# A change to a kernel

A Trainium2 kernel in raw Bass. Each change is traced through the code before it is run; then its result is given, and at the end why.

## The inputs

From the reference program:

~~~python
kernel_name = 'mk_metaformer_d2_conv_nchw512_r4_cc1b7e'
~~~

The reference program's inputs, by name, type and shape:

~~~text
x: float32 [2, 128, 64, 64]
L0_conv_w1: float32 [128, 1, 64, 1]
L0_conv_w2: float32 [128, 1, 1, 64]
L0_conv_g1: float32 [128]
L0_conv_b1: float32 [128]
L0_conv_g2: float32 [128]
L0_conv_b2: float32 [128]
L0_conv_lw1: float32 [256, 128]
L0_conv_lb1: float32 [256]
L0_conv_lw2: float32 [128, 256]
L0_conv_lb2: float32 [128]
L0_ffn_Wr: float32 [8, 128]
L0_ffn_br: float32 [8]
L0_ffn_W1: float32 [8, 128, 512]
L0_ffn_b1: float32 [8, 512]
L0_ffn_W2: float32 [8, 512, 128]
L0_ffn_b2: float32 [8, 128]
L1_conv_w1: float32 [8, 128]
L1_conv_b1: float32 [8]
L1_conv_w2: float32 [128, 8]
L1_conv_b2: float32 [128]
L1_ffn_gate_w: float32 [128, 8]
L1_ffn_gate_b: float32 [8]
L1_ffn_w1: float32 [8, 128, 512]
L1_ffn_b1: float32 [8, 512]
L1_ffn_w2: float32 [8, 512, 128]
L1_ffn_b2: float32 [8, 128]
~~~

## The kernel

This version passes the check below. Parts that the changes do not touch are left out, as marked.

~~~python
from contextlib import ExitStack, contextmanager
import numpy as np
import concourse.bass as bass
from concourse import mybir
ALU = mybir.AluOpType
ACT = mybir.ActivationFunctionType
AX = mybir.AxisListType
F32 = mybir.dt.float32
BF16 = mybir.dt.bfloat16
I32 = mybir.dt.int32
U32 = mybir.dt.uint32
P = 128
IMAGES, SIDE = 2, 64
TOKENS = SIDE * SIDE
BLOCKS = TOKENS // P
GROUP = 4
GROUPS = BLOCKS // GROUP
EXPERTS, CHOICES, HIDDEN = 8, 2, 512
CHUNKS = HIDDEN // P
PAIRS = CHOICES * TOKENS
SLOTS = 256
HALVES = SLOTS // P
TILES = (PAIRS - EXPERTS) // SLOTS + EXPERTS
EMPTY = 2 * PAIRS
RING = 4
KERNELS = 7
UNITS = 4
BIAS = CHUNKS + 1
PEEL = 7
AHEAD = 4
# ... lines 31 to 42 stand in the diff
    def __init__(self, sem=None, eng=None, start=0):
        self.sem, self.eng, self.n, self.x = sem, eng, start, None
    def value(self, back=0):
        n = self.n - back
        return n if self.x is None else self.x + n
    def step(self, ins=None):
        self.n += 1
        if ins is not None:
            ins.then_inc(self.sem, 1)
    def wait(self, back=0):
        self.eng.wait_ge(self.sem, self.value(back))
# ... lines 54 to 63 left out
class Tile:
    def __init__(self, unit, j, i=None):
        self.s, self.i = unit * TILES + j, i
        run = next(r for r in RUNS if unit in r)
        self.first, self.last = run[0] * TILES, (run[-1] + 1) * TILES - 1
        self.loop_unit, self.loop_at = unit, j
    def at(self, d=0):
# ... lines 71 to 118 left out
def build(nc, x, L0_conv_w1, L0_conv_w2, L0_conv_g1, L0_conv_b1, L0_conv_g2, L0_conv_b2, L0_conv_lw1, L0_conv_lb1,
# ... lines 120 to 122 left out
    with ExitStack() as ctx:
        def sb(name, shape, dt=F32):
            return ctx.enter_context(nc.sbuf_tensor(name, shape, dt))
        def ps(name, shape, dt=F32):
            return ctx.enter_context(nc.psum_tensor(name, shape, dt))
        def sem(name):
            return ctx.enter_context(nc.semaphore(name))
        xn_rows = [nc.dram_tensor(f"xn_rows{u}", [TOKENS, P], F32).ap() for u in range(UNITS)]
        y_rows = [nc.dram_tensor(f"y_rows{u}", [PAIRS, P], F32).ap() for u in range(UNITS)]
# ... lines 132 to 137 stand in the diff
        before = sb("before", [P, P], BF16)
        lane = sb("lane", [P, P, BLOCKS], BF16)
        block_no = sb("block_no", [P, TILES * HALVES, BLOCKS], BF16)
        tile_no = sb("tile_no", [P, TILES])
        expert_no = sb("expert_no", [P, EXPERTS])
# ... lines 143 to 147 left out
        conv_w = sb("conv_w", [P, 2, SIDE])
# ... lines 149 to 157 left out
        bias = [sb(f"bias{l}", [P, BIAS, EXPERTS]) for l in range(2)]
# ... lines 159 to 165 left out
        mix_b2 = sb("mix_b2", [P, 1])
        stats = sb("stats", [P, BLOCKS, 6])
# ... lines 168 to 173 stand in the diff
        dots = sb("dots", [P, IMAGES])
        gates = sb("gates", [P, 5, IMAGES])
# ... lines 176 to 189 left out
        n_tiles = sb("n_tiles", [P, 4, EXPERTS])
# ... lines 191 to 198 left out
        lines = shared[:, 12 * P:14 * P].rearrange("p (k b s) -> p k b s", k=2, b=IMAGES)
        hot_block = sb("hot_block", [P, 2, TILES * HALVES, BLOCKS], BF16)
        place_b = sb("place_b", [P, 2, BLOCKS], BF16)
        tile_cmp = sb("tile_cmp", [P, TILES, EXPERTS])
        tile_e = sb("tile_e", [P, TILES])
        rows_f = sb("rows_f", [P, 2, TILES * HALVES])
        bias_mul = sb("bias_mul", [P, TILES, EXPERTS])
# ... lines 206 to 211 stand in the diff
        mix_hot = sb("mix_hot", [P, 3, KERNELS])
        g_slot = sb("g_slot", [P, RING, HALVES], U32)
        s_slot = sb("s_slot", [P, RING, HALVES], U32)
        b_slot = sb("b_slot", [P, 2, BIAS])
# ... lines 216 to 226 left out
        turn_ps = ps("turn_ps", [P, 2, 512])
        acc_ps = ps("acc_ps", [P, 512])
        s_par = sem("params_loaded")
        s_x = [[sem(f"image{b}_part{q}_loaded") for q in range(2)] for b in range(IMAGES)]
        s_const = sem("constants_made")
        s_own = sem("vector_steps")
        s_bias = sem("bias_slot_set")
        s_turned = sem("turn_bank_filled")
        s_freed = [sem(f"turn_bank{i}_freed") for i in range(2)]
        s_acc = sem("acc_bank_filled")
        s_acc_free = sem("acc_bank_freed")
        s_ready = sem("vector_result_for_tensor")
        s_ln = sem("normalised_group_for_tensor")
# ... lines 240 to 248 stand in the diff
        s_gath = [sem(f"gathered{i}") for i in range(RING)]
        s_w = [sem(f"weights_loaded{i}") for i in range(RING)]
# ... lines 251 to 256 left out
        s_yr_ps = sem("out_rows_turned")
        s_yr_sb = sem("out_rows_copied")
# ... lines 259 to 265 stand in the diff
        W2 = [L0_ffn_W2, L1_ffn_w2]
        small = [
            (conv_w[:, 0, :], L0_conv_w1.rearrange("c a h b -> c (a h b)")),
            (conv_w[:, 1, :], L0_conv_w2.rearrange("c a b w -> c (a b w)")),
# ... lines 270 to 287 left out
            (mix_w1[:, :], L1_conv_w1),
            (mix_w2[:, :], L1_conv_w2),
# ... lines 290 to 296 stand in the diff
            def load_weights(t, d):
                unit, at = t.at(d)
                layer, i = divmod(unit, IMAGES)
                if t.old(d - RING):
                    sp.wait_ge(s_y_ps, t.done(d - RING))
# ... lines 302 to 307 left out
            def store_normalised(u):
                sp.wait_ge(s_xn, u + 1)
                sp.dma_start(xn_rows[u].rearrange("(p t) c -> p t c", t=BLOCKS), work_tok[0]) \
                    .then_inc(s_xn_st[u], 16)
            def load_outputs(u):
                last = Tile(u, TILES - 1)
                for d in range(RING):
                    sp.wait_ge(s_scat[last.slot(RING, -d)], last.landed(-d, HALVES))
# ... lines 316 to 334 stand in the diff
            for b in range(IMAGES):
                for q in range(2):
                    h = TOKENS // 2
                    sp.dma_start(state[b][:, q * h:(q + 1) * h],
                                 x[b].rearrange("c h w -> c (h w)")[:, q * h:(q + 1) * h]).then_inc(s_x[b][q], 16)
                if b == 0:
                    for to, source in small:
                        sp.dma_start(to, source).then_inc(s_par, 16)
# ... lines 343 to 359 stand in the diff
                               pattern=[[P, IMAGES], [-1, IMAGES], [1, P]], channel_multiplier=-2).then_inc(s_const, 1)
            pool.memset(resets[:, :, 0:1], 0.0).then_inc(s_const, 1)
            pool.iota(lane[:], [[1, P], [0, BLOCKS]], base=0, channel_multiplier=0, **big).then_inc(s_const, 1)
            pool.iota(block_no[:], [[1, TILES * HALVES], [0, BLOCKS]], base=0, channel_multiplier=0, **big).then_inc(s_const, 1)
            pool.iota(tile_no[:], [[1, TILES]], base=0, channel_multiplier=0, **big).then_inc(s_const, 1)
            pool.iota(row_hi[:], [[TOKENS, CHOICES]], base=0, channel_multiplier=BLOCKS, **big).then_inc(s_const, 1)
            pool.iota(row_lo[:], [[1, BLOCKS]], base=1, channel_multiplier=0, **big).then_inc(s_const, 1)
# ... lines 367 to 372 stand in the diff
                pool.sem_inc(s_begun, 1)
                for h in range(HALVES):
                    pool.indirect_dma_start(xg[:, s, h, :], None, xn_rows[t.at(d)[0]],
                                            bass.IndirectOffsetOnAxis(ap=g_slot[:, s, h:h + 1], axis=0)) \
                        .then_inc(s_gath[s], 16)
            def scatter(t, d):
                s = t.slot(RING, d)
                pool.wait_ge(s_yr_sb, t.done(d))
                pool.sem_inc(s_begun, 1)
# ... lines 382 to 386 left out
            for u in range(UNITS):
                if begins_run(u):
                    pool.wait_ge(s_xn_st[u], 16)
                    for d in range(AHEAD - 1):
                        gather(Tile(u, 0), d)
                def step(t):
                    if t.has(AHEAD - 1):
                        if t.i is None and t.at(AHEAD - 1) == (u + 1, 0):
                            pool.wait_ge(s_xn_st[u + 1], 16)
                        gather(t, AHEAD - 1)
                    if t.has(-2):
                        scatter(t, -2)
                tile_steps(pool, u, step, plan(u))
# ... lines 400 to 417 stand in the diff
                               .rearrange("p a h -> p (a h)"), ACT.Copy).then_inc(s_g_idx, 1)
            def copy_x(t, d):
# ... lines 420 to 422 left out
                act.activation(xT[:, t.slot(2, d), :], xT_ps[:, 0:SLOTS], ACT.Copy).then_inc(s_xt_sb, 1)
            def activate(t):
                s = t.slot(2)
# ... lines 426 to 431 stand in the diff
                func = ACT.Gelu if unit // IMAGES else ACT.Gelu_apprx_tanh
                for c in range(CHUNKS):
                    if c % 2 == 0:
                        act.wait_ge(s_h_ps, t.done(0, 2, c // 2 + 1))
                    ins = act.activation(hT[:, s, c, :], h_ps[c // 2][:, c % 2, :], func, bias=b_slot[:, s, c:c + 1])
                    if c % 2:
                        ins.then_inc(s_h_sb, 1)
# ... lines 439 to 445 left out
            def copy_rows(t, d):
                s = t.slot(RING, d)
                unit, at = t.at(d)
                if t.old(d - RING):
                    act.wait_ge(s_scat[s], t.landed(d - RING, HALVES))
# ... lines 451 to 453 left out
                act.activation(yr[:, s, :, :], yr_ps[:, 0:HALVES, :], ACT.Copy).then_inc(s_yr_sb, 1)
            def route_slots(u):
                act.wait_ge(s_exp_in, 2 + u)
                act.activation(prob[:], za[:], ACT.Exp).then_inc(s_exp, 1)
# ... lines 458 to 465 stand in the diff
            def last_turn(b):
# ... lines 467 to 480 stand in the diff
                    if t.has(0):
                        activate(t)
                    if t.has(-1):
                        copy_y(t, -1)
# ... lines 485 to 501 stand in the diff
        def _(pe):
            used = [0]
            def use():
                n = used[0]
                used[0] += 1
                pe.wait_ge(s_freed[n % 2], n // 2 + 1)
                return turn_ps[:, n % 2, :]
            def turn_blocks(source, group, to_tokens=True):
                bank = use()
                for k in range(GROUP):
                    t = group * GROUP + k
                    mm = pe.transpose(bank[:, k * P:(k + 1) * P], source(t), ident[:])
                mm.then_inc(s_turned, 1)
            def channel(b):
                return lambda t: state[b][:, t * P:(t + 1) * P]
# ... lines 517 to 522 left out
            def route_turn(u):
                layer, b = divmod(u, IMAGES)
                pe.wait_ge(s_state, u + 1)
                pe.wait_ge(s_acc_free, 2 * u + 1)
# ... lines 527 to 530 left out
            def route_slots(u):
# ... lines 532 to 536 left out
            def route_invert(u):
                pe.wait_ge(s_acc_free, 2 * u + 2)
                n = TILES * HALVES
                for k in range(CHOICES):
                    pe.wait_ge(s_hot, u * CHOICES + k + 1)
# ... lines 542 to 545 left out
                    mm.then_inc(s_hot_used, 1)
# ... lines 547 to 550 left out
            def turn_x(t, d):
                pe.wait_ge(s_gath[t.slot(RING, d)], t.landed(d, HALVES))
# ... lines 553 to 585 left out
            def mix_turn(b):
                turn_back(lambda t: work_tok[0][:, t, :])
                turn_back(lambda t: tok[b][:, t, :])
            def mix_score(b):
                wait_ready()
                bank = use()
                pe.matmul(bank[0:EXPERTS, 0:1], mix_w1T[:], gap[:], start=True, stop=True).then_inc(s_turned, 1)
# ... lines 593 to 595 left out
            def last_turn(b):
                turn_back(lambda t: tok[b][:, t, :])
            def tiles(u):
                if begins_run(u):
                    turn_x(Tile(u, 0), 0)
                def step(t):
                    if t.has(1):
                        turn_x(t, 1)
                    if t.has(0):
                        up(t)
                    if t.has(-1):
                        down(t, -1)
                    if t.has(-2):
                        turn_y(t, -2)
# ... lines 610 to 616 stand in the diff
                pe.transpose(bank[:, j * P:(j + 1) * P], lw1[:, j, :], ident[:])
                mm = pe.transpose(bank[:, (2 + j) * P:(3 + j) * P], lw2[:, j, :], ident[:])
# ... lines 619 to 628 left out
            for layer in range(2):
# ... lines 630 to 647 stand in the diff
                for b in range(IMAGES):
# ... lines 649 to 663 left out
            pe.transpose(bank[0:IMAGES, 0:P], gates[:, 1, :], ident[:]).then_inc(s_turned, 1)
            wait_ready()
            bank = use()
            pe.transpose(bank[:, 0:IMAGES], soft[:, 2, :], ident[0:IMAGES, 0:IMAGES]).then_inc(s_turned, 1)
            route_turn(0)
            route_slots(0)
            route_invert(0)
            for u in range(UNITS):
                tiles(u)
# ... lines 673 to 678 stand in the diff
                own.wait()
            def read(n=None):
                bank = turned.n % 2
                turned.step()
                turned.wait()
                return turn_ps[:, bank, :]
# ... lines 685 to 691 left out
            def moments(st, n, m, v, tmp, eps):
# ... lines 693 to 695 left out
                op(dve.scalar_tensor_tensor(tmp, tmp, 0.25, tmp, ALU.mult, ALU.mult))
                op(dve.tensor_tensor(v, st[:, :, 2], st[:, :, 5], ALU.add))
                op(dve.scalar_tensor_tensor(v, v, 1.0 / (2 * n), tmp, ALU.mult, ALU.add))
                op(dve.tensor_scalar(v, v, eps, None, ALU.add))
# ... lines 700 to 741 stand in the diff
            dve.tensor_copy(lw2T.rearrange("p a j -> p (a j)"), bank[:, 2 * P:4 * P]).then_inc(s_freed[(turned.n - 1) % 2], 1)
            bank = read()
# ... lines 744 to 746 left out
            for layer in range(2):
                at = 3 * P + layer * EXPERTS
                op(dve.tensor_copy(bias[layer][:, CHUNKS, :], bank[:, at:at + EXPERTS]))
            for layer in range(2):
                ins = dve.tensor_copy(bias[layer][:, 0:CHUNKS, :], bias1[layer][:].rearrange("p e c -> p c e"))
            ins.then_inc(s_freed[(turned.n - 1) % 2], 1)
            op(dve.tensor_reduce(router_sum[:], router[:], AX.X, ALU.add))
            op(dve.tensor_scalar(router_sum[:], router_sum[:], -1.0 / P, None, ALU.mult))
            dve.tensor_scalar(router[:, 0, :], router[:, 0, :], router_sum[:, 0:1], None, ALU.add)
# ... lines 756 to 772 stand in the diff
            rsqrt(var[:, 0:2], rstd[:, 0:2], tmp_s[:, 0:2])
            op(dve.tensor_tensor(line_mul[:], gamma[:], rstd[:, 0:2], ALU.mult))
            op(dve.tensor_tensor(line_add[:], mean[:, 0:2], line_mul[:], ALU.mult))
# ... lines 776 to 781 left out
            dve.tensor_reduce(dots[:], lines[:, 0, :, :], AX.X, ALU.add).then_inc(s_ready, 1)
            bank = read()
            op(dve.tensor_copy(gates[:, 0, :], bank[:, 0:IMAGES]))
            dve.sem_inc(s_freed[(turned.n - 1) % 2], 1)
            dve.sem_inc(s_ready, 1)
# ... lines 787 to 789 left out
            dve.sem_inc(s_ready, 1)
            dve.sem_inc(s_freed[(turned.n - 1) % 2], 1)
            bank = read()
            op(dve.tensor_scalar(gates[:, 1, :], bank[:, 0:IMAGES], lb2[:], None, ALU.add))
            dve.sem_inc(s_ready, 1)
            dve.sem_inc(s_freed[(turned.n - 1) % 2], 1)
# ... lines 796 to 798 left out
            dve.tensor_scalar(soft_s[:, 1:2], soft_s[:, 0:1], -1.0, None, ALU.mult).then_inc(s_exp_in, 1)
# ... lines 800 to 802 left out
            dve.sem_inc(s_ready, 1)
            dve.sem_inc(s_freed[(turned.n - 1) % 2], 1)
            bank = read()
            op(dve.tensor_copy(gates[:, 2, :], bank[:, 0:IMAGES]))
            dve.sem_inc(s_freed[(turned.n - 1) % 2], 1)
            def gate(b):
                dve.scalar_tensor_tensor(state[b][:], work[b][:], gates[:, 2, b:b + 1], state[b][:],
                                         ALU.mult, ALU.add).then_inc(s_state, 1)
            def one_hot(k):
                op(dve.tensor_reduce(top[:, 1, :], zb[:], AX.X, ALU.max))
                op(dve.tensor_tensor(chosen[:, k, :, :].rearrange("p e t -> p t e"), zb[:],
                                     bc(top[:, 1, :].unsqueeze(2), [P, BLOCKS, EXPERTS]), ALU.is_equal))
            def route(u):
                layer, b = divmod(u, IMAGES)
                hot = u % 2
                full = [P, BLOCKS, EXPERTS]
# ... lines 819 to 824 stand in the diff
                dve.sem_inc(s_acc_free, 1)
                op(dve.tensor_tensor(z[:], z[:], bc(router_b[:, layer, :].unsqueeze(1), full), ALU.add))
                op(dve.tensor_reduce(top[:, 0, :], z[:], AX.X, ALU.max))
                op(dve.tensor_tensor(za[:], z[:], bc(top[:, 0, :].unsqueeze(2), full), ALU.subtract))
                dve.sem_inc(s_exp_in, 1)
# ... lines 830 to 840 left out
                dve.sem_inc(s_freed[(turned.n - 1) % 2], 1)
                bank = read()
                op(dve.tensor_copy(total[:].rearrange("p e t -> p (e t)"), bank[:, 0:EXPERTS * BLOCKS]))
                dve.sem_inc(s_freed[(turned.n - 1) % 2], 1)
# ... lines 845 to 851 left out
                op(dve.tensor_tensor_scan(n_tiles[:, 2, :], n_tiles[:, 1, :], n_tiles[:, 0, :], 0.0, ALU.mult, ALU.add))
                op(dve.tensor_tensor(n_tiles[:, 3, :], n_tiles[:, 2, :], n_tiles[:, 0, :], ALU.subtract))
                op(dve.tensor_scalar(n_tiles[:, 3, :], n_tiles[:, 3, :], float(SLOTS), None, ALU.mult))
# ... lines 855 to 860 stand in the diff
                    op(dve.tensor_copy(place_i[:, 0, :], place[:, 0, :]))
                    op(dve.tensor_scalar(place_i[:, 1, :], place_i[:, 0, :], P - 1, None, ALU.bitwise_and))
# ... lines 863 to 868 stand in the diff
                    dve.tensor_tensor(hot_lane, lane[:], bc(place_b[:, 0, :].unsqueeze(1), [P, P, BLOCKS]),
                                      ALU.is_equal)
                    op(dve.tensor_tensor(hot_block[:, 0, :, :], block_no[:],
                                         bc(place_b[:, 1, :].unsqueeze(1), [P, n, BLOCKS]), ALU.is_equal))
                    op(dve.tensor_tensor(hot_block[:, 1, :, :], hot_block[:, 0, :, :],
# ... lines 874 to 883 stand in the diff
                op(dve.tensor_tensor(prob[:], prob[:], bc(top[:, 2, :].unsqueeze(2), full), ALU.mult))
                for k in range(CHOICES):
                    op(dve.tensor_tensor(za[:], prob[:], chosen[:, k, :, :].rearrange("p e t -> p t e"), ALU.mult))
                    op(dve.tensor_reduce(share[b][:, k, :], za[:], AX.X, ALU.add))
                if layer == 0:
                    op(dve.tensor_tensor(top[:, 3, :], share[b][:, 0, :], share[b][:, 1, :], ALU.add))
# ... lines 890 to 929 stand in the diff
                for t in range(BLOCKS):
                    ins = dve.bn_stats(stats[:, t, :], tok[b][:, t, :])
# ... lines 932 to 945 stand in the diff
                dve.sem_inc(s_ready, 1)
                bank = read()
                op(dve.tensor_scalar(mix_s[:, 0:1], bank[:, 0:1], mix_b2[:], 0.0, ALU.add, ALU.max))
                dve.sem_inc(s_freed[(turned.n - 1) % 2], 1)
# ... lines 950 to 953 left out
                op(dve.tensor_scalar(mix_hot[:, 0, :], step_no[:], mix_s[:, 1:2], mix_s[:, 3:4], ALU.is_equal, ALU.mult))
                op(dve.tensor_scalar(mix_hot[:, 1, :], step_no[:], -1.0, mix_s[:, 1:2], ALU.add, ALU.is_equal))
# ... lines 956 to 978 stand in the diff
                route(b)
            dve.sem_inc(s_buf, 1)
            for b in range(IMAGES):
                combine(b)
                mix(b)
                dve.sem_inc(s_buf, 1)
# ... lines 985 to 992 stand in the diff
        'L0_conv_lb1', 'L0_conv_lw2', 'L0_conv_lb2', 'L0_ffn_Wr', 'L0_ffn_br', 'L0_ffn_W1', 'L0_ffn_b1', 'L0_ffn_W2',
# ... lines 994 to 1008 left out
~~~

## The check

Each version is built for the chip and then run in the instruction-level simulator with its race detector on. The run must end, and the outputs must be finite and agree with the reference within bounds. A version can fail by a data race, a semaphore race, a deadlock, NaN or inf, wrong values, a read of memory that it has not written, or a refusal by the build. The simulator fills memory that was never written with NaN and refuses most reads of bytes that still belong to an earlier tile.

## Change 1, to the kernel above

~~~diff
--- before.py
+++ after.py
@@ -31,12 +31,12 @@
 TURNS = (TILES - AHEAD - PEEL) // RING
 RUNS = [(0, 1), (2,), (3,)]
 WHEN = [
-    [(7, "route_turn", 1), (11, "route_slots", 1), (15, "route_store", 1), (15, "route_invert", 1)],
-    [(3, "outputs", 0), (15, "mix_turn", 0), (19, "mix_score", 0), (39, "outputs", 1), (39, "route_turn", 2),
-     (39, "route_slots", 2), (39, "route_store", 2), (39, "route_invert", 2)],
-    [(7, "mix_turn", 1), (11, "mix_score", 1), (31, "route_turn", 3), (39, "route_slots", 3),
-     (39, "route_store", 3), (39, "route_invert", 3)],
-    [(0, "outputs", 2), (11, "last_turn", 0), (15, "last_store", 0), (39, "outputs", 3), (39, "last_turn", 1),
+    [(7, "route_turn", 1), (7, "route_slots", 1), (11, "route_rows", 1), (11, "route_store", 1), (11, "route_invert", 1)],
+    [(3, "outputs", 0), (7, "mix_turn", 0), (11, "mix_score", 0), (39, "outputs", 1), (39, "route_turn", 2),
+     (39, "route_slots", 2), (39, "route_rows", 2), (39, "route_store", 2), (39, "route_invert", 2)],
+    [(3, "mix_turn", 1), (7, "mix_score", 1), (31, "route_turn", 3), (31, "route_slots", 3),
+     (35, "route_rows", 3), (35, "route_store", 3), (35, "route_invert", 3)],
+    [(0, "outputs", 2), (7, "last_turn", 0), (7, "last_store", 0), (39, "outputs", 3), (39, "last_turn", 1),
      (39, "last_store", 1)],
 ]
 class Count:
@@ -132,6 +132,7 @@
         state = [sb(f"state{b}", [P, TOKENS]) for b in range(IMAGES)]
         tok = [sb(f"tok{b}", [P, BLOCKS, P]) for b in range(IMAGES)]
         work = [sb(f"work{i}", [P, TOKENS]) for i in range(3)]
+        tok_flat = [t[:].rearrange("p t c -> p (t c)") for t in tok]
         work_tok = [w[:].rearrange("p (t c) -> p t c", t=BLOCKS) for w in work]
         ident = sb("ident", [P, P])
         ones = sb("ones", [P, P], BF16)
@@ -168,6 +169,7 @@
         mean = sb("mean", [P, BLOCKS])
         rstd = sb("rstd", [P, BLOCKS])
         var = sb("var", [P, BLOCKS])
+        shift = sb("shift", [P, BLOCKS])
         tmp_s = sb("tmp_s", [P, BLOCKS])
         line_mul = sb("line_mul", [P, 2])
         line_add = sb("line_add", [P, 2])
@@ -206,6 +208,7 @@
         tile_expert = [sb(f"tile_expert{i}", [P, TILES], I32) for i in range(2)]
         tile_rows = [sb(f"tile_rows{i}", [P, TILES, 2, HALVES]) for i in range(2)]
         tile_bias = [sb(f"tile_bias{i}", [P, TILES, BIAS]) for i in range(2)]
+        gap_parts = sb("gap_parts", [P, GROUPS])
         gap = sb("gap", [P, 1])
         mix_h = sb("mix_h", [EXPERTS, 1])
         mix_s = sb("mix_s", [P, 4])
@@ -240,9 +243,14 @@
         s_state = sem("state_for_tensor")
         s_exp_in = sem("exp_input_ready")
         s_exp = sem("exp_done")
+        s_stats = sem("token_statistics_ready")
+        s_mul = sem("products_with_conv_weights_made")
+        s_mul_used = sem("work2_product_summed")
         s_xn = sem("normalised_rows_ready")
         s_xn_st = [sem(f"normalised_rows_stored{u}") for u in range(UNITS)]
-        s_table = sem("tile_tables_ready")
+        s_experts = sem("tile_experts_ready")
+        s_rows = sem("tile_rows_ready")
+        s_biases = sem("tile_biases_ready")
         s_hot = sem("one_hots_ready")
         s_hot_used = sem("one_hots_used")
         s_g_idx = sem("gather_rows_set")
@@ -259,7 +267,7 @@
         s_scat = [sem(f"scattered{i}") for i in range(RING)]
         s_begun = sem("indirect_dmas_begun")
         s_buf = sem("work_buffers_free")
-        s_y_in = [sem(f"expert_rows_loaded{u}") for u in range(UNITS)]
+        s_y_in = [[sem(f"outputs{u}_choice{k}_loaded") for k in range(CHOICES)] for u in range(UNITS)]
         s_out = sem("image_out_ready")
         s_done = sem("output_stored")
         W1 = [L0_ffn_W1, L1_ffn_w1]
@@ -290,7 +298,10 @@
             (mix_b1[:, :], L1_conv_b1.rearrange("(c a) -> c a", a=1)),
             (mix_b2[:, :], L1_conv_b2.rearrange("(c a) -> c a", a=1)),
         ]
-        CONSTS = 14
+        IDENT, CONSTS = 2, 16
+        def banks_read(eng, n):
+            for i in range(2):
+                eng.wait_ge(s_freed[i], (n + 1 - i) // 2 + 1)
         block = ctx.enter_context(nc.Block())
         @block.sync
         def _(sp):
@@ -316,19 +327,21 @@
                 sp.wait_ge(s_buf, u + 1)
                 for k in range(CHOICES):
                     sp.dma_start(work_tok[1 + k], y_rows[u].rearrange("(k p t) c -> k p t c", k=CHOICES, t=BLOCKS)[k]) \
-                        .then_inc(s_y_in[u], 16)
+                        .then_inc(s_y_in[u][k], 16)
             def store_image(b):
-                sp.wait_ge(s_out, b + 1)
-                sp.dma_start(out[b].rearrange("c h w -> c (h w)"), state[b][:]).then_inc(s_done, 16)
+                for q in range(2):
+                    half = slice(q * TOKENS // 2, (q + 1) * TOKENS // 2)
+                    sp.wait_ge(s_out, 2 * b + q + 1)
+                    sp.dma_start(out[b].rearrange("c h w -> c (h w)")[:, half], state[b][:, half]).then_inc(s_done, 16)
             def weights(u):
                 if begins_run(u):
-                    sp.wait_ge(s_table, u + 1)
+                    sp.wait_ge(s_experts, u + 1)
                     for d in range(AHEAD - 1):
                         load_weights(Tile(u, 0), d)
                 def step(t):
                     if t.has(AHEAD - 1):
                         if t.i is None and t.at(AHEAD - 1) == (u + 1, 0):
-                            sp.wait_ge(s_table, u + 2)
+                            sp.wait_ge(s_experts, u + 2)
                         load_weights(t, AHEAD - 1)
                 tile_steps(sp, u, step, plan(u, route_store=store_normalised, outputs=load_outputs,
                                              last_store=store_image))
@@ -343,17 +356,18 @@
             store_normalised(0)
             for u in range(UNITS):
                 weights(u)
-            sp.wait_ge(s_done, 16 * IMAGES)
+            sp.wait_ge(s_done, 16 * 2 * IMAGES)
         @block.gpsimd
         def _(pool):
             big = dict(allow_small_or_imprecise_dtypes=True)
             pool.memset(ident[:], 0.0).then_inc(s_const, 1)
+            pool.wait_ge(s_const, 1)
+            pool.affine_select(out=ident[:], in_=ident[:], compare_op=ALU.not_equal, fill=1.0, base=0,
+                               pattern=[[-1, P]], channel_multiplier=1).then_inc(s_const, 1)
             pool.memset(ones[:], 1.0).then_inc(s_const, 1)
             pool.memset(spread, 0.0).then_inc(s_const, 1)
             pool.memset(resets[:], 1.0).then_inc(s_const, 1)
-            pool.wait_ge(s_const, 4)
-            pool.affine_select(out=ident[:], in_=ident[:], compare_op=ALU.not_equal, fill=1.0, base=0,
-                               pattern=[[-1, P]], channel_multiplier=1).then_inc(s_const, 1)
+            pool.wait_ge(s_const, IDENT + 3)
             pool.affine_select(out=before[:], in_=ones[:], compare_op=ALU.is_ge, fill=0.0, base=-1,
                                pattern=[[1, P]], channel_multiplier=-1).then_inc(s_const, 1)
             pool.affine_select(out=spread, in_=spread, compare_op=ALU.not_equal, fill=1.0, base=0,
@@ -367,6 +381,18 @@
             pool.iota(rank_no[:], [[-1, EXPERTS]], base=EXPERTS, channel_multiplier=0, **big).then_inc(s_const, 1)
             pool.iota(expert_no[:], [[1, EXPERTS]], base=0, channel_multiplier=0, **big).then_inc(s_const, 1)
             pool.iota(step_no[:], [[1, KERNELS]], base=0, channel_multiplier=0, **big).then_inc(s_const, 1)
+            for b in range(IMAGES):
+                banks_read(pool, 2 * IMAGES * GROUPS - (GROUPS if b == 0 else 0) + (3 if b else 0))
+                if b == 0:
+                    pool.wait_ge(s_par, 16 * len(small))
+                img = work[b][:].rearrange("p (h w) -> p h w", h=SIDE)
+                by_h, by_w = (m.rearrange("p (h w) -> p h w", h=SIDE) for m in (tok_flat[b], work[2][:]))
+                pool.tensor_tensor(by_h, img, conv_w[:, 0, :].unsqueeze(2).to_broadcast([P, SIDE, SIDE]), ALU.mult) \
+                    .then_inc(s_mul, 1)
+                if b:
+                    pool.wait_ge(s_mul_used, b)
+                pool.tensor_tensor(by_w, img, conv_w[:, 1, :].unsqueeze(1).to_broadcast([P, SIDE, SIDE]), ALU.mult) \
+                    .then_inc(s_mul, 1)
             def gather(t, d):
                 s = t.slot(RING, d)
                 pool.wait_ge(s_g_idx, t.done(d))
@@ -400,18 +426,21 @@
         @block.scalar
         def _(act):
             turned = Count(s_turned, act)
-            def copy_turned(to, source=lambda bank: bank):
-                for g in range(1, GROUPS, 2):
-                    turned.step()
-                    s = turned.n % 2
-                    turned.step()
-                    turned.wait()
-                    act.activation(to(g), source(turn_ps[:, s, :]), ACT.Copy).then_inc(s_freed[s], 1)
+            def next_bank():
+                s = turned.n % 2
+                turned.step()
+                turned.wait()
+                return s, turn_ps[:, s, :]
             def to_tokens(b):
-                copy_turned(lambda g: tok[b][:, g * GROUP:(g + 1) * GROUP, :],
-                            lambda bank: bank.rearrange("p (t c) -> p t c", t=GROUP))
-            def to_channels(dst):
-                copy_turned(lambda g: dst[:, g * 512:(g + 1) * 512])
+                for g in range(GROUPS):
+                    s, bank = next_bank()
+                    act.activation(tok[b][:, g * GROUP:(g + 1) * GROUP, :], bank.rearrange("p (t c) -> p t c", t=GROUP),
+                                   ACT.Copy).then_inc(s_freed[s], 1)
+            def to_channels(dst, sums=None):
+                for g in range(GROUPS):
+                    s, bank = next_bank()
+                    more = {} if sums is None else dict(accum_out=sums[:, g:g + 1])
+                    act.activation(dst[:, g * 512:(g + 1) * 512], bank, ACT.Copy, **more).then_inc(s_freed[s], 1)
             def set_gather(t, d):
                 unit, at = t.at(d)
                 act.activation(g_slot[:, t.slot(RING, d), :], tile_rows[unit % 2][:, bass.ds(at, 1), 0, :]
@@ -426,6 +455,8 @@
                 unit, at = t.at()
                 if t.old(-2):
                     act.wait_ge(s_y_sb, t.done(-2))
+                if t.i is None and at == 0:
+                    act.wait_ge(s_biases, unit + 1)
                 act.activation(b_slot[:, s, :], tile_bias[unit % 2][:, bass.ds(at, 1), :]
                                .rearrange("p a n -> p (a n)"), ACT.Copy).then_inc(s_bias, 1)
                 act.wait_ge(s_bias, t.done())
@@ -458,8 +489,16 @@
                 turned.n += 2
             def route_turn(u):
                 to_tokens(u % IMAGES)
+            def route_rows(u):
+                if u:
+                    act.wait_ge(s_xn_st[u - 1], 16)
+                act.wait_ge(s_stats, u + 1)
+                for t in range(BLOCKS):
+                    ins = act.activation(work_tok[0][:, t, :], tok[u % IMAGES][:, t, :], ACT.Identity,
+                                         bias=shift[:, t:t + 1], scale=rstd[:, t:t + 1])
+                ins.then_inc(s_xn, 1)
             def mix_turn(b):
-                to_channels(work[1])
+                to_channels(work[1], gap_parts)
                 to_channels(state[b])
             def mix_score(b):
                 turned.n += 2
@@ -467,14 +506,14 @@
                 to_channels(state[b])
             def tiles(u):
                 if begins_run(u):
-                    act.wait_ge(s_table, u + 1)
+                    act.wait_ge(s_rows, u + 1)
                     for d in range(AHEAD):
                         set_gather(Tile(u, 0), d)
                     copy_x(Tile(u, 0), 0)
                 def step(t):
                     if t.has(AHEAD):
                         if t.i is None and t.at(AHEAD) == (u + 1, 0):
-                            act.wait_ge(s_table, u + 2)
+                            act.wait_ge(s_rows, u + 2)
                         set_gather(t, AHEAD)
                     if t.has(1):
                         copy_x(t, 1)
@@ -485,17 +524,19 @@
                     if t.has(-2):
                         copy_rows(t, -2)
                 tile_steps(act, u, step, plan(u, route_turn=route_turn, route_slots=route_slots, mix_turn=mix_turn,
-                                              mix_score=mix_score, last_turn=last_turn))
-            turned.n += 3
+                                              route_rows=route_rows, mix_score=mix_score, last_turn=last_turn))
             for b in range(IMAGES):
                 to_tokens(b)
-                to_channels(work[b])
+            to_channels(work[0])
+            turned.n += 3
+            to_channels(work[1])
             act.wait_ge(s_exp_in, 1)
             act.activation(soft[:, 1, :], soft[:, 0, :], ACT.Exp, bias=soft_s[:, 1:2], accum_out=soft_s[:, 2:3]) \
                 .then_inc(s_exp, 1)
             turned.n += 5
             route_turn(0)
             route_slots(0)
+            route_rows(0)
             for u in range(UNITS):
                 tiles(u)
         @block.tensor
@@ -610,7 +651,19 @@
                 tile_steps(pe, u, step, plan(u, route_turn=route_turn, route_slots=route_slots,
                                              route_invert=route_invert, mix_turn=mix_turn, mix_score=mix_score,
                                              last_turn=last_turn))
-            pe.wait_ge(s_const, CONSTS + 2)
+            ln = [0]
+            def turn_back(source, groups=range(GROUPS)):
+                for g in groups:
+                    ln[0] += 1
+                    pe.wait_ge(s_ln, ln[0])
+                    turn_blocks(source, g)
+            pe.wait_ge(s_const, IDENT)
+            for b in range(IMAGES):
+                for g in range(GROUPS):
+                    if g % (GROUPS // 2) == 0:
+                        pe.wait_ge(s_x[b][g // (GROUPS // 2)], 16)
+                    turn_blocks(channel(b), g)
+            turn_back(lambda t: tok[0][:, t, :])
             pe.wait_ge(s_par, 16 * len(small))
             bank = use()
             for j in range(2):
@@ -630,18 +683,8 @@
                 mm = pe.transpose(bank[:, layer * EXPERTS:(layer + 1) * EXPERTS], router[:, layer, :],
                                   ident[0:EXPERTS, 0:EXPERTS])
             mm.then_inc(s_turned, 1)
-            ln = [0]
-            def turn_back(source, groups=range(GROUPS)):
-                for g in groups:
-                    ln[0] += 1
-                    pe.wait_ge(s_ln, ln[0])
-                    turn_blocks(source, g)
-            for b in range(IMAGES):
-                for g in range(GROUPS):
-                    if g % (GROUPS // 2) == 0:
-                        pe.wait_ge(s_x[b][g // (GROUPS // 2)], 16)
-                    turn_blocks(channel(b), g)
-                turn_back(lambda t: tok[b][:, t, :])
+            turn_back(lambda t: tok[1][:, t, :])
+            pe.wait_ge(s_const, CONSTS)
             wait_ready()
             bank = use()
             for row in range(IMAGES):
@@ -673,6 +716,7 @@
         @block.vector
         def _(dve):
             own = Count(s_own, dve)
+            groups = Count(s_ln, dve)
             turned = Count(s_turned, dve)
             def op(ins):
                 own.step(ins)
@@ -700,42 +744,33 @@
             def token_stats(eps):
                 moments(stats[:], P // 2, mean[:], var[:], tmp_s[:], eps)
                 rsqrt(var[:], rstd[:], tmp_s[:])
-            def copied(n=None):
-                for i in range(2):
-                    dve.wait_ge(s_freed[i], (turned.n + 1 - i) // 2 + 1)
             def to_tokens(b):
                 for g in range(GROUPS):
                     s = turned.n % 2
-                    if g % 2 == 0:
-                        dve.tensor_copy(tok[b][:, g * GROUP:(g + 1) * GROUP, :],
-                                        read().rearrange("p (t c) -> p t c", t=GROUP)).then_inc(s_freed[s], 1)
-                    else:
-                        turned.step()
+                    turned.step()
                     dve.wait_ge(s_freed[s], (turned.n - 1) // 2 + 2)
                     for t in range(g * GROUP, (g + 1) * GROUP):
                         ins = dve.bn_stats(stats[:, t, :], tok[b][:, t, :])
                 op(ins)
-            def to_channels(dst):
-                for g in range(0, GROUPS, 2):
-                    s = turned.n % 2
-                    dve.tensor_copy(dst[:, g * 512:(g + 1) * 512], read()).then_inc(s_freed[s], 1)
-                    turned.step()
-                copied()
-            def normalise(src, dst, signal):
+            def to_channels(groups=GROUPS):
+                turned.n += groups
+                banks_read(dve, turned.n)
+            def normalise(src, dst):
                 for g in range(GROUPS):
                     for t in range(g * GROUP, (g + 1) * GROUP):
                         ins = dve.tensor_scalar(dst[:, t, :], src[:, t, :], mean[:, t:t + 1], rstd[:, t:t + 1],
                                                 ALU.subtract, ALU.mult)
-                    if signal:
-                        ins.then_inc(s_ln, 1)
-                if not signal:
-                    op(ins)
+                    groups.step(ins)
             def bc(ap, shape):
                 return ap.to_broadcast(shape)
             for i in range(2):
                 dve.sem_inc(s_freed[i], 1)
             dve.sem_inc(s_acc_free, 1)
-            dve.wait_ge(s_const, CONSTS + 2)
+            to_tokens(0)
+            turned.n += GROUPS
+            token_stats(1e-6)
+            normalise(tok[0], tok[0])
+            turned.n += GROUPS
             dve.wait_ge(s_par, 16 * len(small))
             bank = read()
             dve.tensor_copy(lw1T.rearrange("p a j -> p (a j)"), bank[:, 0:2 * P])
@@ -756,17 +791,18 @@
             dve.tensor_scalar(router[:, 1, :], router[:, 1, :], router_sum[:, 1:2], None, ALU.add).then_inc(s_ready, 1)
             bank = read()
             dve.tensor_copy(routerT[:].rearrange("p l e -> p (l e)"), bank[:, 0:2 * EXPERTS]).then_inc(s_freed[(turned.n - 1) % 2], 1)
+            turned.n -= 2 * GROUPS + 3
+            to_tokens(1)
+            token_stats(1e-6)
+            normalise(tok[1], tok[1])
+            turned.n += 2 * GROUPS + 3
             for b in range(IMAGES):
-                to_tokens(b)
-                token_stats(1e-6)
-                normalise(tok[b], tok[b], True)
-                to_channels(work[b])
-                img = work[b][:].rearrange("p (h w) -> p h w", h=SIDE)
-                mul = work[2][:].rearrange("p (h w) -> p h w", h=SIDE)
-                op(dve.tensor_tensor(mul, img, bc(conv_w[:, 0, :].unsqueeze(2), [P, SIDE, SIDE]), ALU.mult))
-                op(dve.tensor_reduce(lines[:, 0, b, :], mul.rearrange("p h w -> p w h"), AX.X, ALU.add))
-                op(dve.tensor_tensor(mul, img, bc(conv_w[:, 1, :].unsqueeze(1), [P, SIDE, SIDE]), ALU.mult))
-                op(dve.tensor_reduce(lines[:, 1, b, :], mul, AX.X, ALU.add))
+                for k in range(2):
+                    product = (tok_flat[b] if k == 0 else work[2][:]).rearrange("p (h w) -> p h w", h=SIDE)
+                    dve.wait_ge(s_mul, 2 * b + k + 1)
+                    op(dve.tensor_reduce(lines[:, k, b, :], product.rearrange("p h w -> p w h") if k == 0 else product,
+                                         AX.X, ALU.add))
+                dve.sem_inc(s_mul_used, 1)
             for k in range(2):
                 op(dve.bn_stats(stats[:, k, :], lines[:, k, :, :].rearrange("p b s -> p (b s)")))
             moments(stats[:, 0:2, :], SIDE, mean[:, 0:2], var[:, 0:2], tmp_s[:, 0:2], 1e-5)
@@ -819,6 +855,8 @@
                 ranks = bc(rank_no[:].unsqueeze(1), full)
                 to_tokens(b)
                 token_stats(1e-5)
+                op(dve.scalar_tensor_tensor(shift[:], mean[:], -1.0, rstd[:], ALU.mult, ALU.mult))
+                dve.sem_inc(s_stats, 1)
                 dve.wait_ge(s_acc, u + 1)
                 op(dve.tensor_tensor(z[:], acc_ps[:, 0:BLOCKS * EXPERTS].rearrange("p (t e) -> p t e", e=EXPERTS),
                                      bc(rstd[:].unsqueeze(2), full), ALU.mult))
@@ -855,6 +893,13 @@
                 op(dve.tensor_tensor(upto[:], upto[:], total[:], ALU.subtract))
                 op(dve.tensor_tensor(upto[:], upto[:], prefix[:], ALU.add))
                 op(dve.tensor_tensor(upto[:], upto[:], bc(n_tiles[:, 3, :].unsqueeze(2), [P, EXPERTS, BLOCKS]), ALU.add))
+                def tile_experts():
+                    op(dve.tensor_tensor(tile_cmp[:], bc(n_tiles[:, 2, :].unsqueeze(1), [P, TILES, EXPERTS]),
+                                         bc(tile_no[:].unsqueeze(2), [P, TILES, EXPERTS]), ALU.is_le))
+                    op(dve.tensor_reduce(tile_e[:], tile_cmp[:], AX.X, ALU.add))
+                    op(dve.tensor_scalar(tile_e[:], tile_e[:], float(EXPERTS - 1), None, ALU.min))
+                    op(dve.tensor_copy(tile_expert[hot][:], tile_e[:]))
+                    dve.sem_inc(s_experts, 1)
                 for k in range(CHOICES):
                     op(dve.tensor_tensor(total[:], upto[:], chosen[:, k, :, :], ALU.mult))
                     op(dve.tensor_reduce(place[:, 0, :], total[:].rearrange("p e t -> p t e"), AX.X, ALU.add))
@@ -863,6 +908,8 @@
                     op(dve.tensor_scalar(place_i[:, 2, :], place_i[:, 0, :], P.bit_length() - 1, None,
                                          ALU.logical_shift_right))
                     op(dve.tensor_copy(place_b[:], place_i[:, 1:3, :]))
+                    if k:
+                        tile_experts()
                     if u or k:
                         dve.wait_ge(s_hot_used, u * CHOICES + k)
                     n = TILES * HALVES
@@ -874,10 +921,26 @@
                                          bc(row_lo[:].unsqueeze(1), [P, n, BLOCKS]), ALU.mult))
                     dve.tensor_scalar(hot_block[:, 0, :, :], hot_block[:, 0, :, :], row_hi[:, k:k + 1], None,
                                       ALU.mult).then_inc(s_hot, 1)
-                if u:
-                    dve.wait_ge(s_xn_st[u - 1], 16)
-                normalise(tok[b], work_tok[0], False)
-                dve.sem_inc(s_xn, 1)
+                dve.wait_ge(s_hot_used, (u + 1) * CHOICES)
+                n = TILES * HALVES
+                op(dve.tensor_copy(rows_f[:, 0:2, :], acc_ps[:, 0:2 * n].rearrange("p (a q) -> p a q", a=2)))
+                dve.sem_inc(s_acc_free, 1)
+                op(dve.tensor_tensor(rows_f[:, 0, :], rows_f[:, 0, :], rows_f[:, 1, :], ALU.add))
+                op(dve.tensor_scalar(rows_f[:, 1, :], rows_f[:, 0, :], 0.0, float(EMPTY), ALU.is_equal, ALU.mult))
+                op(dve.scalar_tensor_tensor(rows_f[:, 0, :], rows_f[:, 0, :], -1.0, rows_f[:, 1, :], ALU.add, ALU.add))
+                op(dve.tensor_copy(tile_rows[hot][:, :, 1, :], rows_f[:, 0, :].rearrange("p (j h) -> p j h", h=HALVES)))
+                op(dve.tensor_scalar(rows_f[:, 1, :], rows_f[:, 0, :], float(TOKENS), -float(TOKENS), ALU.is_ge, ALU.mult))
+                op(dve.tensor_tensor(rows_f[:, 1, :], rows_f[:, 1, :], rows_f[:, 0, :], ALU.add))
+                op(dve.tensor_scalar(tile_rows[hot][:, :, 0, :], rows_f[:, 1, :].rearrange("p (j h) -> p j h", h=HALVES),
+                                     float(TOKENS - 1), None, ALU.min))
+                dve.sem_inc(s_rows, 1)
+                op(dve.tensor_tensor(tile_cmp[:], bc(tile_e[:].unsqueeze(2), [P, TILES, EXPERTS]),
+                                     bc(expert_no[:].unsqueeze(1), [P, TILES, EXPERTS]), ALU.is_equal))
+                for c in range(BIAS):
+                    op(dve.tensor_tensor(bias_mul[:], tile_cmp[:],
+                                         bc(bias[layer][:, c, :].unsqueeze(1), [P, TILES, EXPERTS]), ALU.mult))
+                    op(dve.tensor_reduce(tile_bias[hot][:, :, c], bias_mul[:], AX.X, ALU.add))
+                dve.sem_inc(s_biases, 1)
                 dve.wait_ge(s_exp, u + 2)
                 op(dve.tensor_reduce(top[:, 2, :], prob[:], AX.X, ALU.add))
                 op(dve.reciprocal(top[:, 2, :], top[:, 2, :]))
@@ -890,40 +953,16 @@
                     op(dve.reciprocal(top[:, 3, :], top[:, 3, :]))
                     op(dve.tensor_tensor(share[b][:], share[b][:], bc(top[:, 3, :].unsqueeze(1), [P, CHOICES, BLOCKS]),
                                          ALU.mult))
-                op(dve.tensor_tensor(tile_cmp[:], bc(n_tiles[:, 2, :].unsqueeze(1), [P, TILES, EXPERTS]),
-                                     bc(tile_no[:].unsqueeze(2), [P, TILES, EXPERTS]), ALU.is_le))
-                op(dve.tensor_reduce(tile_e[:], tile_cmp[:], AX.X, ALU.add))
-                op(dve.tensor_scalar(tile_e[:], tile_e[:], float(EXPERTS - 1), None, ALU.min))
-                op(dve.tensor_copy(tile_expert[hot][:], tile_e[:]))
-                op(dve.tensor_tensor(tile_cmp[:], bc(tile_e[:].unsqueeze(2), [P, TILES, EXPERTS]),
-                                     bc(expert_no[:].unsqueeze(1), [P, TILES, EXPERTS]), ALU.is_equal))
-                for c in range(BIAS):
-                    op(dve.tensor_tensor(bias_mul[:], tile_cmp[:],
-                                         bc(bias[layer][:, c, :].unsqueeze(1), [P, TILES, EXPERTS]), ALU.mult))
-                    op(dve.tensor_reduce(tile_bias[hot][:, :, c], bias_mul[:], AX.X, ALU.add))
-                dve.wait_ge(s_hot_used, (u + 1) * CHOICES)
-                n = TILES * HALVES
-                op(dve.tensor_copy(rows_f[:, 0:2, :], acc_ps[:, 0:2 * n].rearrange("p (a q) -> p a q", a=2)))
-                dve.sem_inc(s_acc_free, 1)
-                op(dve.tensor_tensor(rows_f[:, 0, :], rows_f[:, 0, :], rows_f[:, 1, :], ALU.add))
-                op(dve.tensor_scalar(rows_f[:, 1, :], rows_f[:, 0, :], 0.0, float(EMPTY), ALU.is_equal, ALU.mult))
-                op(dve.scalar_tensor_tensor(rows_f[:, 0, :], rows_f[:, 0, :], -1.0, rows_f[:, 1, :], ALU.add, ALU.add))
-                op(dve.tensor_copy(tile_rows[hot][:, :, 1, :], rows_f[:, 0, :].rearrange("p (j h) -> p j h", h=HALVES)))
-                op(dve.tensor_scalar(rows_f[:, 1, :], rows_f[:, 0, :], float(TOKENS), -float(TOKENS), ALU.is_ge, ALU.mult))
-                op(dve.tensor_tensor(rows_f[:, 1, :], rows_f[:, 1, :], rows_f[:, 0, :], ALU.add))
-                op(dve.tensor_scalar(tile_rows[hot][:, :, 0, :], rows_f[:, 1, :].rearrange("p (j h) -> p j h", h=HALVES),
-                                     float(TOKENS - 1), None, ALU.min))
-                dve.sem_inc(s_table, 1)
             def combine(u):
                 b = u % IMAGES
-                dve.wait_ge(s_y_in[u], 16 * CHOICES)
                 for k in range(CHOICES):
+                    dve.wait_ge(s_y_in[u][k], 16)
                     last = k == CHOICES - 1 and u >= IMAGES
                     for t in range(BLOCKS):
                         ins = dve.scalar_tensor_tensor(tok[b][:, t, :], work_tok[1 + k][:, t, :],
                                                        share[b][:, k, t:t + 1], tok[b][:, t, :], ALU.mult, ALU.add)
                         if last and t % GROUP == GROUP - 1:
-                            ins.then_inc(s_ln, 1)
+                            groups.step(ins)
                     if not last:
                         op(ins)
             def mix(b):
@@ -932,14 +971,22 @@
                 op(ins)
                 token_stats(1e-6)
                 dve.wait_ge(s_xn_st[1 + b], 16)
-                normalise(tok[b], work_tok[0], True)
-                to_channels(work[1])
+                normalise(tok[b], work_tok[0])
                 for g in range(GROUPS):
                     ap = tok[b][:, g * GROUP:(g + 1) * GROUP, :]
-                    dve.tensor_tensor(ap, ap, work_tok[0][:, g * GROUP:(g + 1) * GROUP, :], ALU.add).then_inc(s_ln, 1)
-                to_channels(state[b])
-                op(dve.tensor_reduce(gap[:], work[1][:], AX.X, ALU.add))
+                    groups.wait(GROUPS - 1)
+                    groups.step(dve.tensor_tensor(ap, ap, work_tok[0][:, g * GROUP:(g + 1) * GROUP, :], ALU.add))
+                to_channels()
+                to_channels()
+                op(dve.tensor_reduce(gap[:], gap_parts[:], AX.X, ALU.add))
                 dve.tensor_scalar(gap[:], gap[:], 1.0 / TOKENS, None, ALU.mult).then_inc(s_ready, 1)
+                pool_in = work[1][:].rearrange("p (h w) -> p h w", h=SIDE)
+                across = work[2][:].rearrange("p (h w) -> p h w", h=SIDE)
+                last, edge = SIDE - 1, SIDE - 2
+                def grow_across(k):
+                    dve.tensor_tensor(across[:, :, 1:last], pool_in[:, :, 0:edge], pool_in[:, :, 2:SIDE], ALU.max)
+                    op(dve.tensor_copy(across[:, :, 0:SIDE:last], pool_in[:, :, 1:last:edge - 1]))
+                grow_across(1)
                 bank = read()
                 op(dve.tensor_scalar(mix_h[:], bank[0:EXPERTS, 0:1], mix_b1[:], 0.0, ALU.add, ALU.max))
                 dve.sem_inc(s_freed[(turned.n - 1) % 2], 1)
@@ -956,23 +1003,17 @@
                 op(dve.tensor_scalar(mix_hot[:, 1, :], mix_hot[:, 1, :], mix_s[:, 2:3], None, ALU.mult))
                 op(dve.tensor_tensor(mix_hot[:, 0, :], mix_hot[:, 0, :], mix_hot[:, 1, :], ALU.add))
                 op(dve.scalar_tensor_tensor(state[b][:], work[1][:], mix_hot[:, 0, 0:1], state[b][:], ALU.mult, ALU.add))
-                pool_in = work[1][:].rearrange("p (h w) -> p h w", h=SIDE)
-                across = work[2][:].rearrange("p (h w) -> p h w", h=SIDE)
-                last, edge = SIDE - 1, SIDE - 2
-                def grow(k):
-                    dve.tensor_tensor(across[:, :, 1:last], pool_in[:, :, 0:edge], pool_in[:, :, 2:SIDE], ALU.max)
-                    op(dve.tensor_copy(across[:, :, 0:SIDE:last], pool_in[:, :, 1:last:edge - 1]))
-                    if k == 1:
+                for k in range(1, KERNELS):
+                    if k > 1:
+                        grow_across(k)
+                    else:
                         op(dve.tensor_tensor(across, across, pool_in, ALU.max))
                     dve.tensor_tensor(pool_in[:, 1:last, :], across[:, 0:edge, :], across[:, 2:SIDE, :], ALU.max)
                     op(dve.tensor_copy(pool_in[:, 0:SIDE:last, :], across[:, 1:last:edge - 1, :]))
                     if k == 1:
                         op(dve.tensor_tensor(pool_in, across, pool_in, ALU.max))
-                    ins = dve.scalar_tensor_tensor(state[b][:], work[1][:], mix_hot[:, 0, k:k + 1], state[b][:],
-                                                   ALU.mult, ALU.add)
-                    op(ins)
-                for k in range(1, KERNELS):
-                    grow(k)
+                    op(dve.scalar_tensor_tensor(state[b][:], work[1][:], mix_hot[:, 0, k:k + 1], state[b][:],
+                                                ALU.mult, ALU.add))
                 dve.sem_inc(s_state, 1)
             for b in range(IMAGES):
                 gate(b)
@@ -985,8 +1026,9 @@
                 route(2 + b)
             for b in range(IMAGES):
                 combine(2 + b)
-                to_channels(state[b])
-                dve.sem_inc(s_out, 1)
+                for _ in range(2):
+                    to_channels(GROUPS // 2)
+                    dve.sem_inc(s_out, 1)
                 if b == 0:
                     dve.sem_inc(s_buf, 1)
 _INS = ['x', 'L0_conv_w1', 'L0_conv_w2', 'L0_conv_g1', 'L0_conv_b1', 'L0_conv_g2', 'L0_conv_b2', 'L0_conv_lw1',
~~~

### Trace

1. Hunks in order.
 - `WHEN`: event positions move, and a `route_rows` event is added.
 - `tok_flat`, `shift`, `gap_parts`: one alias and two small SBUF buffers.
 - Semaphores: `s_stats`, `s_mul`, `s_mul_used` are new; `s_table` splits into `s_experts`, `s_rows`, `s_biases`; `s_y_in` is now per choice.
 - `IDENT, CONSTS = 2, 16` and a shared `banks_read`.
 - SP: half-image stores, new waits.
 - Pool: `ident` comes first, and the conv products go into `tok_flat[b]` and `work[2]`.
 - ACT: empties every turn bank, writes `gap_parts`, and writes `work_tok[0]` in `route_rows`.
 - PE: startup order changes.
 - DVE: startup order, `shift`, early `tile_experts`, the split tables, `mix` and the final stores.

2. Constants. Pool increments: ident memset 1, ident select 2, ones 3, spread 4, resets 5, and `wait_ge(s_const, IDENT + 3)` = 5. Then before 6, spread select 7, resets slice 8, lane 9, block_no 10, tile_no 11, row_hi 12, row_lo 13, rank_no 14, expert_no 15, step_no 16. `CONSTS = 16` agrees with the old 14 + 2. PE waits for 2 before its first transpose, which reads only `ident`. DVE lost its own constants wait, but `dve.wait_ge(s_mul, 2 * b + k + 1)` follows Pool work issued after all iotas, and later banks come from PE after `pe.wait_ge(s_const, CONSTS)`. Closed for the printed uses.

3. Startup bank numbers, GROUPS = 8. PE: image 0 uses 0..7, image 1 uses 8..15, turn-back of `tok[0]` 16..23, parameters 24..26, turn-back of `tok[1]` 27..34. ACT: 0..15, then 16..23, `turned.n += 3`, then 27..34. DVE: 0..7, +8 = 16, +8 = 24, three reads give 27, minus 19 = 8, image 1 gives 16, plus 19 = 35. All three agree. For use 8, DVE waits `s_freed[0]` ≥ 8//2 + 2 = 6: one initial increment plus uses 0, 2, 4, 6, 8. Correct.

4. Does startup deadlock? Use 24 needs ACT to free 22, which needs `s_ln` 1..8 from `normalise(tok[0], tok[0])`; DVE issues that before it reads 24. Use 27 needs `s_ln` 9, issued after DVE's three reads. No cycle.

5. Pool products. For b = 0, `banks_read(pool, 24)` waits for 13 and 13, so uses 0..23 are freed: `work[0]` is written and PE has finished reading `tok[0]`. For b = 1, n = 35: bank 0 waits for 18 + 1 = 19, bank 1 for 17 + 1 = 18. Uses up to 34 are freed. `work[2]` is rewritten only after `pool.wait_ge(s_mul_used, b)`. All operands are SBUF, legal for GpSimd. `conv_w` is covered by the `s_par` wait.

6. Split tables. SP waits `s_experts`, ACT waits `s_rows` before `set_gather`, and `s_biases` when `t.i is None and at == 0`. `tile_e` is kept from `tile_experts()` until the bias compare, and nothing printed overwrites it. `tile_rows[0]` and `tile_bias[0]` are rewritten in `route(2)`, after unit 0's ACT reads, which precede the ACT bank releases of `route_turn(2)` that DVE awaits. Closed.

7. `mix`: after `normalise`, groups.n = N + 8, so `groups.wait(GROUPS - 1)` waits for N + 1 at g = 0, and each step advances it by one. `gap_parts` is complete when both banks are freed, since its writes belong to the activations that free them. `grow_across(1)` reads `work[1]` after the same waits. `across` in `work[2]` is free of loads, since those wait on `s_buf`. Final stores: `s_out` reaches 2b + q + 1 after four groups each, matching SP. The total on `s_done` is 16·2·2 = 64. Closed.

8. `route_rows` reads `tok[u % IMAGES]`, `shift` and `rstd` on ACT. DVE formerly did this normalisation itself, in its own order. Which DVE write to `rstd` comes next for each u, and what holds it back?
 - u = 0: the next write is `token_stats` in `route(1)`. It follows `dve.wait_ge(s_freed[s], ...)` on banks that ACT frees in `route_turn(1)`, issued after `route_rows(0)` on ACT's strict FIFO. Ordered.
 - u = 1: the next write is `token_stats(1e-6)` in `mix(0)`, after `combine(0)` waits `s_y_in[0][k]`. SP issues those loads at (3, "outputs", 0) of unit 1, after `route_store` 1 of unit 0, whose `sp.wait_ge(s_xn, u + 1)` waits for ACT's second `s_xn`. Ordered.

9. u = 2. The DVE sequence is `combine(0)`, `mix(0)`, `s_buf`, `route(2)`, then `combine(1)`, `mix(1)`. `route(2)` writes `rstd` and `shift` and increments `s_stats` to 3. ACT's order at position 39 of unit 1 is `route_turn`, `route_slots`, `route_rows`. After `s_stats`, DVE waits `s_acc`, turn banks from PE, `s_hot_used` from PE, and `s_exp` ≥ 4. The `s_exp` increment comes from `route_slots(2)`, before `route_rows(2)`. None shows that `route_rows(2)` has run.

10. Can `combine(1)` supply the order? It waits `s_y_in[1][k]`. On SP, (39, "outputs", 1) stands before (39, "route_store", 2), so these loads need unit 1's scatters and `s_buf` ≥ 2 (raised after `mix(0)`), not `s_xn` ≥ 3. ACT's `copy_rows` for those scatters also precede `route_rows(2)`. `combine(1)` touches `tok[1]`, while ACT reads `tok[0]`: no conflict there.

11. `mix(1)` then runs 32 `bn_stats`, `op(ins)`, `token_stats(1e-6)`, and only afterwards `dve.wait_ge(s_xn_st[1 + b], 16)`, that is `s_xn_st[2]`. `token_stats` writes `rstd[:]` through `rsqrt(var[:], rstd[:], tmp_s[:])`. ACT's 32 activations with `scale=rstd[:, t:t + 1]` are unordered with that write. The wait that would cover it comes one line too late. It protects `work_tok[0]` but not `rstd`. `shift` itself is next written in `route(3)`, after that wait.

12. Could the omitted lines close it? The printed waits of `route` on other engines are only on events ACT issues before `route_rows(2)` or on PE. ACT's next printed signals to DVE are the bank releases of `mix_turn(1)`, which need `s_ln` from `mix(1)`'s later `normalise`. In time, the ACT pass probably ends long before DVE finishes the one-hot and bias work, so values would likely be right. The ordering is still missing.

13. For u = 3, `combine(2)` and `combine(3)` compute no statistics, so nothing rewrites `rstd`.

14. Weighing: bank counts, constants, tables and stores close. The one fault met is a write-after-read on `rstd` between DVE's `token_stats` in `mix(1)` and ACT's `route_rows(2)`, with no semaphore chain between them. Forecast: a data race reported by the detector; the remaining chance of passing lies in a detector that sees only accesses close in time.

Verdict before the run: it fails with a data race (chance of passing: 27 in 100).

### Result

The version failed with a data race.

~~~text
RaceCondition: Single-core race (core 0)
WRITE(rstd) without proper synchronization with prior op READ(rstd) which is Activation instruction #921, but this WRITE is only synchronized with Activation instructions through #920.
Prior Instruction I-3691 : ACT Activation wait:S[token_statistics_ready]>=3 out=[dt.float32@work0_set:[[4096, 128], [1, 128]]] in=[dt.float32@tok0_set:[[4096, 128], [1, 128]], dt.float32@shift_set:[[32, 128], [1, 1]], dt.float32@rstd_set:[[32, 128], [1, 1]], 0] func=ActivationFunctionType.Identity 
Current Instruction I-9281 : DVE TensorScalarPtr wait:S[vector_steps]>=428 out=[dt.int32@rstd_set:[[32, 128], [1, 32]]] in=[dt.int32@tmp_s_set:[[32, 128], [1, 32]], -1, 1597463007] op0=AluOpType.mult reverse0=False op1=AluOpType.add reverse1=False apply_transpose=False is_tensor_scalar_addr=False is_scalar_tensor_tensor=False is_tensor_tensor_scan=False negate_second_output=False  update:S[vector_steps]++1
~~~

## Trying a fix

Step 11 found this fault. Activation I-3691, waiting for `token_statistics_ready` at 3, belongs to `route_rows(2)`, ACT number 921; DVE's I-9281 is the write to `rstd` in `mix(1)`, ordered only through ACT 920. The covering wait must precede `token_stats(1e-6)`; moving it needs no new semaphore.

~~~diff
--- before.py
+++ after.py
@@ -970,6 +970,6 @@
                     ins = dve.bn_stats(stats[:, t, :], tok[b][:, t, :])
                 op(ins)
+                dve.wait_ge(s_xn_st[1 + b], 16)
                 token_stats(1e-6)
-                dve.wait_ge(s_xn_st[1 + b], 16)
                 normalise(tok[b], work_tok[0])
                 for g in range(GROUPS):
~~~

In `mix(1)` the wait on `s_xn_st[2]` follows SP's `s_xn` wait for 3, which the last activation of `route_rows(2)` raises, so all its reads of `rstd` precede the write. `token_stats` raises only DVE's own counter, so waiting earlier adds no cycle, and no count or space changes. The main risk is a second fault in the later, not yet checked part: layer 1's last combines, the half-image stores, or left-out lines. Chance of passing: 83 in 100.

The patched version passed the check.

The run confirms that the moved wait orders `route_rows(2)` before the `rstd` write and that nothing else fails the check (not run on a chip). The patch cures the fault. It gives up overlapping `token_stats` with the store. `dve.wait_ge(s_xn, 2 + b)` there would also order the reads, not run. That I-9281 is `mix(1)`'s write is borne out by the run, since the patch only moves the wait ahead of `token_stats`, and `mix(0)` comes before `route(2)`. That `token_stats` "raises only DVE's own counter" rests on left-out lines of `rsqrt` and `moments`.

## Why change 1 failed

In the passing kernel DVE did this normalisation itself, with `normalise(tok[b], work_tok[0], False)` inside `route`, so reads and rewrites of `rstd` stood on one engine in program order, with `op(ins)` waiting for the last of the reads, and that protected them.

The deciding rule is in the Trainium skill's architecture page: engines synchronise only through semaphores, and unsynced access to the same memory is a real hazard. A chip has the same missing edge. Whether DVE ever overtakes ACT there is a matter of timing, not run.

The trace in hindsight. Steps 9 to 11 decided it, and the result and the patched version bear them out.

Step 4 is false in a number: "Use 24 needs ACT to free 22, which needs `s_ln` 1..8". Use 22 is the seventh group of 16..23, so it needs 7; the eighth belongs to use 23. The absence of a cycle stands.

Step 1 says too much with "ACT: empties every turn bank". ACT empties the banks of the block transposes. DVE still reads and frees others, such as uses 24 to 26, which ACT skips with `turned.n += 3`. Step 3 counts them correctly.

Steps 10 and 12 rested partly on left-out lines, namely the event placement in `plan` and `tile_steps` and the waits hidden in `route`. The result settles that none of these orders the pair. Step 12's view that ACT would finish first stays a guess.

To carry over. When a computation moves from the engine that rewrites its operands to another engine, find every later rewrite of each operand and check that semaphores order the moved reads before it, not merely before the rewrite of the output buffer.
